# A change to a kernel

A Trainium2 kernel in raw Bass. Each change is traced through the code before it is run; then its result is given, and at the end why.

## The inputs

From the reference program:

~~~python
kernel_name = 'mk_perceiver_d2_seqx_r8_e801e3'
~~~

The reference program's inputs, by name, type and shape:

~~~text
x: float32 [1, 64, 128]
ctx_1024: float32 [1, 6272, 128]
L0_xattn_W: float32 [128, 128]
L0_xattn_b: float32 [128]
L0_attn_Wq: float32 [128, 128]
L0_attn_Wk: float32 [128, 128]
L0_attn_Wv: float32 [128, 128]
L0_attn_Wo: float32 [128, 128]
L0_attn_Wg1: float32 [128, 8]
L0_attn_Wg2: float32 [8, 128]
L0_attn_ln_w: float32 [128]
L0_attn_ln_b: float32 [128]
L0_ffn_attn_mask: bool [512, 512]
L0_ffn_Wg: float32 [128, 16]
L0_ffn_Wq: float32 [16, 128, 64]
L0_ffn_bq: float32 [16, 64]
L0_ffn_Wkv: float32 [16, 128, 128]
L0_ffn_bkv: float32 [16, 128]
L0_ffn_Wo: float32 [16, 64, 128]
L0_ffn_bo: float32 [128]
L0_ffn_ln_g: float32 [128]
L0_ffn_ln_b: float32 [128]
L1_xattn_qkv_w: float32 [384, 128]
L1_xattn_qkv_b: float32 [384]
L1_xattn_sa_out_w: float32 [128, 128]
L1_xattn_sa_out_b: float32 [128]
L1_xattn_in_proj_w: float32 [384, 128]
L1_xattn_in_proj_b: float32 [384]
L1_xattn_mha_out_w: float32 [128, 128]
L1_xattn_mha_out_b: float32 [128]
L1_xattn_lin1_w: float32 [512, 128]
L1_xattn_lin1_b: float32 [512]
L1_xattn_lin2_w: float32 [128, 512]
L1_xattn_lin2_b: float32 [128]
L1_xattn_ln1_g: float32 [128]
L1_xattn_ln1_b: float32 [128]
L1_xattn_ln2_g: float32 [128]
L1_xattn_ln2_b: float32 [128]
L1_xattn_ln3_g: float32 [128]
L1_xattn_ln3_b: float32 [128]
L1_attn_rms_w: float32 [128]
L1_attn_in_W: float32 [128, 512]
L1_attn_in_b: float32 [512]
L1_attn_conv_w: float32 [256, 4]
L1_attn_conv_b: float32 [256]
L1_attn_A_log: float32 [256, 16]
L1_attn_dbc_W: float32 [256, 48]
L1_attn_dbc_b: float32 [48]
L1_attn_dup_W: float32 [16, 256]
L1_attn_dup_b: float32 [256]
L1_attn_out_W: float32 [256, 128]
L1_attn_out_b: float32 [128]
L1_ffn_W_exp: float32 [128, 512]
L1_ffn_b_exp: float32 [512]
L1_ffn_up_weights: float32 [9, 256, 2, 2]
L1_ffn_up_bias: float32 [512]
L1_ffn_down_weights: float32 [9, 256, 2, 2]
L1_ffn_W_con: float32 [512, 128]
L1_ffn_b_con: float32 [128]
L1_ffn_down_bias: float32 [128]
~~~

## The kernel

This version passes the check below. Parts that the changes do not touch are left out, as marked.

~~~python
from contextlib import ExitStack
import numpy as np
import concourse.bass as bass
from concourse import mybir
T = 64
D = 128
M = 6272
TILES = M // D
CHUNK = 4
CHUNKS = -(-TILES // CHUNK)
HALF0 = 25
HALF1 = TILES - HALF0
H0, HD0 = 16, 8
H1, HD1 = 8, 16
PAIRS = H1 // 2
N = 16
DI = 256
FF = 512
FB = FF // D
STAGES = 9
LO = 5
RING = 4
EPS = 1e-5
RMS_EPS = 1e-6
FIRST = [("W0", D), ("ident", D), ("b0", 1), ("swap", D), ("pair_sum", D), ("stack", T), ("W0T", D)]
KV = [("WvT", D)]
MATS = [("Wq", D), ("Wk", D), ("Wv", D), ("Wg1", HD0), ("Wo", D), ("rotT", D), ("cosT", T), ("sinT", T),
# ... lines 28 to 30 left out
LATE = [("lin1T", FF), ("lin1_b", FB), ("lin2T", FB * D), ("rms_w", 1), ("in_W", 2 * DI), ("in_b", 4),
        ("conv_w", 8), ("conv_b", 2), ("A_log", 2 * N), ("dbc_W", 2 * 48), ("dup_b", 2), ("out_W", 2 * D),
        ("up_bias", FB)]
BFLY = [("exp", FF), ("conT", FF)]
PACKS = {"first": FIRST, "kv": KV, "mats": MATS, "late": LATE, "bfly": BFLY}
ROWS = ["b0", "sa_out_b", "mha_out_b", "lin2_b", "out_b", "b_con", "down_bias"]
WIDE = ["ffn_g", "ffn_b", "ln1_g", "ln1_b", "ln2_g", "ln2_b", "ln3_g", "ln3_b"]
SMALL = [("Wg2", D), ("dup_W", 2 * D), ("dt_b", 1), ("bc_b", 1), ("own", N), ("onesB", D), ("onesC", D),
         ("b_exp", 32), ("coef_lo", LO * 2 * 32), ("coef_hi", (STAGES - LO) * 2 * 16)]
def offsets(entries):
    at, out = 0, {}
    for name, width in entries:
        out[name] = (at, at + width)
        at += width
    return out, at
def build(nc, x_in, ctxT_in, ctxN_in, first_in, kv_in, mats_in, late_in, bfly_in, rows_in, wide_in, small_in, coef_in, out):
    f32 = mybir.dt.float32
    ACT = mybir.ActivationFunctionType
    ALU = mybir.AluOpType
    X = mybir.AxisListType.X
    ctx = ExitStack()
    with ctx:
        sems = {}
        def sem(name):
            if name not in sems:
                sems[name] = ctx.enter_context(nc.semaphore(name))
            return sems[name]
        def sb(name, *shape):
            return ctx.enter_context(nc.sbuf_tensor(name, list(shape), f32))
# ... lines 60 to 64 left out
        small = sb("p_small", 32, small_w)
        def of(p, name, lo=0, hi=None):
            a, b = place[p][name]
            return pack[p][:, a + lo:(a + hi if hi is not None else b)]
        def sm(name, rows):
            a, b = small_at[name]
            return small[0:rows, a:b]
        rows = sb("rows", 1, len(ROWS) * D)
        def row(name):
            i = ROWS.index(name)
            return rows[0:1, i * D:(i + 1) * D]
        wide = sb("wide", T, len(WIDE) * D)
        def wd(name):
            i = WIDE.index(name)
            return wide[:, i * D:(i + 1) * D]
        ident = of("first", "ident")
        ctxT = sb("ctxT", D, M)
        V = sb("V", D, TILES, D)
        scoresA = sb("scoresA", D, M)
        big = sb("big", D, M)
        ctxN = big[:, :].rearrange("p (t c) -> p t c", c=D)
        scores = [scoresA, big]
        pT = sb("pT", D, 4, CHUNK * D)
        coefs = sb("coefs", D, RING, 2, FF)
        x = sb("x", T, D)
        half_power = sb("half_power", T, 1)
        ones = sb("ones", 1, T)
        LN = 12
        stats, mv = sb("stats", T, 6 * LN), sb("mv", T, 2 * LN)
        var_eps, rstd = sb("var_eps", T, LN), sb("rstd", T, LN)
        norm = sb("norm", T, LN * D)
        def nm(i):
            return norm[:, i * D:(i + 1) * D]
        x1, x2, x3, x4, x5, x6 = (sb(f"x{i}", T, D) for i in range(1, 7))
        used = [0]
        def after(_name, parts, *shape):
            n = int(np.prod(shape))
            flat = V[0:parts].rearrange("p t c -> p (t c)")[:, used[0]:used[0] + n]
            used[0] += n
            assert used[0] <= M
            if len(shape) == 1:
                return flat
            names = "abc"[:len(shape)]
            return flat.rearrange(f"p ({' '.join(names)}) -> p {' '.join(names)}", **dict(zip(names, shape)))
# ... lines 109 to 119 left out
        gated, yT = sb("gated", T, D), sb("yT", D, T)
        x2b, zg, tgtT, vT, t1, z6T = sb("x2b", T, D), sb("zg", T, D), sb("tgtT", D, T), sb("vT", D, T), sb("t1", T, D), sb("z6T", D, T)
        xg, x_q, q_all = sb("xg", T, D), sb("x_q", T, D), sb("q_all", D, T)
        q_wide = sb("q_wide", D, H1, T)
        qk1 = sb("qk1", D, H1, T)
        cp1 = sb("cp1", D, PAIRS)
        max1, sum1 = sb("max1", D, PAIRS, 16), sb("sum1", D, PAIRS, 16)
        nmax1, l1, rl1 = sb("nmax1", D, PAIRS), sb("l1", D, PAIRS), sb("rl1", D, PAIRS)
        oS, ca, caT = sb("oS", D, 2, D), sb("ca", T, D), sb("caT", D, T)
        t2, z7T, x7g, x7, hT, t3, z8g, x3b = after("t2", T, D), after("z7T", D, T), after("x7g", T, D), after("x7", T, D), after("hT", D, FB, T), after("t3", T, D), after("z8g", T, D), sb("x3b", T, D)
        sq, msum, rms_h, hmT = after("sq", T, D), after("msum", T, 1), after("rms_h", T, D), after("hmT", D, T)
        pad = sb("pad", D, 2, T + 3)
        xc, tanh_xc, xs2 = after("xc", D, 2, T), after("tanh_xc", D, 2, T), after("xs2", D, 2, T)
        gT, tanh_g, gs2 = after("gT", D, 2, T), after("tanh_g", D, 2, T), after("gs2", D, 2, T)
# ... lines 134 to 143 left out
        partner = sb("partner", D, FF)
        wup, wdn = hidden["up"][STAGES % 2], after("wdn", D, FB, D)
        b_lo, b_hi = [sm("b_exp", 16), sb("b_lo", 16, 32)[:]], [sb("b_hiA", 32, 16)[:], sb("b_hiB", 32, 16)[:]]
        b_partner = sb("b_partner", 32, 32)
        beff = after("beff", D, FB)
        PS = ctx.enter_context(nc.psum_tensor("PS", [D, 8, 512], f32))
        S_BANKS, T_BANKS, O_BANKS, F_BANKS = (0, 1), (2, 3), (4, 7), (5, 6)
        def width(c):
            return min(CHUNK, TILES - CHUNK * c) * D
        STEPS = [("up", k) for k in range(STAGES)] + [("dn", k) for k in reversed(range(STAGES))]
        def by_scalar(g, c):
            return c % 2 == 1 and g < PAIRS - 1
        def ctxT_pieces(j):
            a = HALF0 * D
            return (1024 * j, min(1024 * j + 1024, a)), (a + 1024 * j, min(a + 1024 * j + 1024, M))
        def ctxN_pieces(j):
            return (8 * j, min(8 * j + 8, HALF0)), (HALF0 + 8 * j, min(HALF0 + 8 * j + 8, TILES))
        block = ctx.enter_context(nc.Block())
        @block.sync
        def _(sp):
            sp.dma_start(x[:], x_in).then_inc(sem("x_in"), 16)
            sp.dma_start(pack["first"][:], first_in).then_inc(sem("first_in"), 16)
            for j in range(4):
                for lo, hi in ctxT_pieces(j):
                    if lo < hi:
                        sp.dma_start(ctxT[:, lo:hi], ctxT_in[:, lo:hi]).then_inc(sem(f"ctxT_in{j}"), 16)
            for j in range(4):
                for lo, hi in ctxN_pieces(j):
                    if lo < hi:
                        sp.dma_start(ctxN[:, lo:hi, :], ctxN_in[:, lo:hi, :]).then_inc(sem(f"ctxN_in{j}"), 16)
                if j == 2:
                    sp.dma_start(rows[:], rows_in).then_inc(sem("rows_in"), 16)
                    sp.dma_start(pack["kv"][:], kv_in).then_inc(sem("kv_in"), 16)
            sp.dma_start(pack["mats"][:], mats_in).then_inc(sem("mats_in"), 16)
            sp.dma_start(small[:], small_in).then_inc(sem("small_in"), 16)
            sp.dma_start(pack["bfly"][:], bfly_in).then_inc(sem("bfly_in"), 16)
            sp.dma_start(wide[:], wide_in).then_inc(sem("wide_in"), 16)
            sp.dma_start(pack["late"][:], late_in).then_inc(sem("late_in"), 16)
            for i in range(2 * STAGES):
                if i >= RING:
                    sp.wait_ge(sem("coefs_used"), i - RING + 1)
                sp.dma_start(coefs[:, i % RING, :, :].rearrange("p j f -> p (j f)"), coef_in[i:i + 1, :].to_broadcast([D, 2 * FF])).then_inc(sem(f"coefs_in{i % RING}"), 16)
            sp.wait_ge(sem("x6"), 1)
            sp.dma_start(out, x6[:]).then_inc(sem("stored"), 16)
# ... lines 188 to 190 left out
            def rsqrt(i):
                pool.wait_ge(sem("var_ready"), i + 1)
                pool.tensor_tensor(rstd[:, i:i + 1], var_eps[:, i:i + 1], half_power[:], ALU.pow).then_inc(sem("rstd_ready"), 1)
            steps = [0]
            def link(ins):
                steps[0] += 1
                ins.then_inc(sem("pool_step"), 1)
                pool.wait_ge(sem("pool_step"), steps[0])
            def butterfly(dst, src, t, coef, stride):
                def half(ap, h):
                    return ap.rearrange("p (n h s) -> p n h s", h=2, s=stride)[:, :, h, :]
                for h in range(2):
                    link(pool.tensor_tensor(half(t, h), half(src, 1 - h), half(coef[:, 1, :], h), ALU.mult))
                link(pool.tensor_tensor(dst, src, coef[:, 0, :], ALU.mult))
                link(pool.tensor_tensor(dst, dst, t, ALU.add))
            stages = iter(enumerate(STEPS))
            def stage(n=1):
                for _ in range(n):
                    i, (which, k) = next(stages)
                    bufs, m = hidden[which], i % STAGES
                    pool.wait_ge(sem(f"coefs_in{i % RING}"), 16 * (i // RING + 1))
                    butterfly(bufs[(m + 1) % 2], bufs[m % 2], partner[:], coefs[:, i % RING], 1 << k)
                    pool.sem_inc(sem("coefs_used"), 1)
# ... lines 214 to 258 left out
        def _(act):
            A = act.activation
            fills = iter(range(CHUNKS))
            def fill(n=1):
                for _ in range(n):
                    c = next(fills)
                    act.wait_ge(sem("fill"), c + 1)
                    A(V[:, c * CHUNK:c * CHUNK + width(c) // D, :], PS[:, F_BANKS[c % 2], 0:width(c)].rearrange("p (t c) -> p t c", c=D),
                      ACT.Copy).then_inc(sem("fill_out"), 1)
            act.wait_ge(sem("nmax0"), 1)
            for j in range(7):
                P, w = (D, 512) if j < 6 else (T, D)
                s = scoresA[0:P, 512 * j:512 * j + w]
                A(s, s, ACT.Exp, bias=nmax0[0:P], accum_out=lsum[0:P, j:j + 1]).then_inc(sem("exp0"), 1)
            act.wait_ge(sem("nmaxM"), 1)
            A(w0[:], nmax0[:], ACT.Exp, scale=-1.0, bias=nmaxM[:]).then_inc(sem("w0"), 1)
            fill(1)
            act.wait_ge(sem("qkT"), 1)
            A(tanh_qk[:], PS[:, 0, 0:2 * T].rearrange("p (a n) -> p a n", a=2), ACT.Tanh, scale=0.5).then_inc(sem("tanh_qk"), 1)
            act.wait_ge(sem("g1"), 1)
            A(g1T[:], PS[0:HD0, 1, 0:T], ACT.Copy).then_inc(sem("g1T"), 1)
            act.wait_ge(sem("v0"), 1)
            act.wait_ge(sem("v_zero"), 1)
            for h in range(2):
                P = slice(T * h, T * h + T)
                A(v_halves[P, h, :], PS[P, 2, T * h:T * h + T], ACT.Copy).then_inc(sem("v_halves"), 1)
            act.wait_ge(sem("gate"), 1)
            A(tanh_gate[:], PS[0:T, 7, 256:256 + D], ACT.Tanh, scale=0.5).then_inc(sem("tanh_gate"), 1)
            fill(10)
            act.wait_ge(sem("v1"), 1)
            A(vT[:], PS[:, 1, 0:T], ACT.Identity, bias=of("mats", "sa_bv")).then_inc(sem("vT"), 1)
            fill(2)
            act.wait_ge(sem("late_in"), 16)
            A(expA[:].rearrange("p b n -> p (b n)"), of("late", "A_log"), ACT.Exp).then_inc(sem("expA"), 1)
            act.wait_ge(sem("b_turned"), 1)
            A(b_hi[0], PS[0:32, 7, 384:400], ACT.Copy).then_inc(sem("b_hi"), 1)
            def turned(g, c):
                n = g * CHUNKS + c
                act.wait_ge(sem("turned"), n + 1)
                if n >= 4:
                    act.wait_ge(sem("pv"), n - 3)
                A(pT[:, n % 4, 0:width(c)], PS[:, T_BANKS[n % 2], 0:width(c)], ACT.Copy).then_inc(sem("pT_act"), 1)
            for g in range(PAIRS):
                act.wait_ge(sem("nmax1"), g + 1)
                for c in range(CHUNKS + 2):
                    if c < CHUNKS:
                        s = scores[g % 2][:, 512 * c:512 * c + width(c)]
                        A(s, s, ACT.Exp, bias=nmax1[:, g:g + 1], accum_out=sum1[:, g, c:c + 1]).then_inc(sem("exp1"), 1)
                    if c >= 2 and by_scalar(g, c - 2):
                        turned(g, c - 2)
            act.wait_ge(sem("dn_turned"), 1)
            A(wdn[:, :, :], PS[:, 7, :].rearrange("p (b c) -> p b c", b=FB), ACT.Copy).then_inc(sem("wdn"), 1)
            act.wait_ge(sem("lin1_b"), 1)
            for b in (2, 3):
                A(hT[:, b, :], PS[:, 1, T * (b - 2):T * (b - 1)], ACT.Relu, bias=of("late", "lin1_b", b, b + 1)).then_inc(sem("h_act"), 1)
            act.wait_ge(sem("gate1"), 1)
            for b in range(2):
                A(gT[:, b, :], PS[:, 1, T * b:T * b + T], ACT.Identity, bias=of("late", "in_b", 2 + b, 3 + b)).then_inc(sem("gT"), 1)
            act.wait_ge(sem("gT"), 2)
            A(tanh_g[:], gT[:], ACT.Tanh, scale=0.5).then_inc(sem("tanh_g"), 1)
            act.wait_ge(sem("xc"), 1)
            A(tanh_xc[:], xc[:], ACT.Tanh, scale=0.5).then_inc(sem("tanh_xc"), 1)
            act.wait_ge(sem("dt_low"), 1)
            A(dtT[:], PS[0:N, 2, 0:T], ACT.Identity, scale=0.5, bias=sm("dt_b", N)).then_inc(sem("dtT"), 1)
            act.wait_ge(sem("zneg"), 1)
            A(ez[:], zneg[:], ACT.Exp).then_inc(sem("ez"), 1)
            act.wait_ge(sem("ez"), 1)
            A(lz[:], ez[:], ACT.Ln, bias=1.0).then_inc(sem("lz"), 1)
            for b in range(2):
                act.wait_ge(sem("dA"), b + 1)
                A(decay[:, b, :, 1:T], dA[:, b, :, 1:T], ACT.Exp, scale=-1.0).then_inc(sem("decay"), 1)
            act.wait_ge(sem("beff"), 1)
            act.wait_ge(sem("h6"), 1)
            for b in range(FB):
                A(gl6[:, b, :], PS[:, 0, T * b:T * b + T], ACT.Gelu, bias=beff[:, b:b + 1]).then_inc(sem("gelu"), 1)
        @block.vector
        def _(dve):
            steps = [0]
            def link(ins):
                steps[0] += 1
                ins.then_inc(sem("dve_step"), 1)
                dve.wait_ge(sem("dve_step"), steps[0])
            norms = [0]
            def layer_norm(src, eps=EPS):
                i = norms[0]
                norms[0] += 1
                link(dve.bn_stats(stats[:, 6 * i:6 * i + 6], src))
                link(dve.bn_aggr(mv[:, 2 * i:2 * i + 2], stats[:, 6 * i:6 * i + 6]))
                dve.tensor_scalar(var_eps[:, i:i + 1], mv[:, 2 * i + 1:2 * i + 2], eps, None, ALU.add).then_inc(sem("var_ready"), 1)
                dve.wait_ge(sem("rstd_ready"), i + 1)
                dve.tensor_scalar(nm(i), src, mv[:, 2 * i:2 * i + 1], rstd[:, i:i + 1], ALU.subtract, ALU.mult).then_inc(sem("normed"), 1)
            dve.memset(scoresA[T:D, 3072:3200], 0.0).then_inc(sem("scores_tail"), 1)
            dve.memset(cmax[T:D, 6:7], -3.0e38).then_inc(sem("cmax_tail"), 1)
            dve.memset(lsum[T:D, 6:7], 0.0).then_inc(sem("lsum_tail"), 1)
            dve.memset(v_halves[:], 0.0).then_inc(sem("v_zero"), 1)
            dve.memset(pad[:, :, 0:3], 0.0).then_inc(sem("pad_zero"), 1)
            dve.wait_ge(sem("x_in"), 16)
            layer_norm(x[:])
            dve.wait_ge(sem("norm_turned"), 1)
            dve.tensor_copy(xnT[:], PS[:, 7, 0:T].unsqueeze(1).to_broadcast([D, 2, T])).then_inc(sem("norm_columns"), 1)
            dve.wait_ge(sem("qW"), 1)
            dve.tensor_copy(qWT[:], PS[:, 7, 64:64 + T]).then_inc(sem("qWT"), 1)
            link(dve.tensor_copy(cp[:], PS[:, 7, 128:129]))
            for j in range(7):
                P, w = (D, 512) if j < 6 else (T, D)
                dve.wait_ge(sem("s0"), j + 1)
                dve.tensor_scalar(scoresA[0:P, 512 * j:512 * j + w], PS[0:P, S_BANKS[j % 2], 0:w], cp[0:P], None,
                                  ALU.add, ALU.max, accum_out=cmax[0:P, j:j + 1]).then_inc(sem("s0_out"), 1)
            dve.wait_ge(sem("s0_out"), 7)
            dve.wait_ge(sem("cmax_tail"), 1)
            dve.tensor_reduce(nmax0[:], cmax[:, 0:7], X, ALU.max, negate=True).then_inc(sem("nmax0"), 1)
            dve.wait_ge(sem("nmax_other"), 1)
            dve.tensor_tensor(nmaxM[:], PS[:, 7, 130:131], nmax0[:], ALU.min).then_inc(sem("nmaxM"), 1)
            for c in range(7):
                w = 512 if c < 6 else D
                dve.wait_ge(sem("turned0"), c + 1)
                if c >= 3:
                    dve.wait_ge(sem("pv0"), c - 2)
                dve.tensor_copy(pT[:, c % 3, 0:w], PS[:, T_BANKS[c % 2], 0:w]).then_inc(sem("pT0"), 1)
            dve.wait_ge(sem("exp0"), 7)
            dve.wait_ge(sem("lsum_tail"), 1)
# ... lines 380 to 385 left out
            dve.wait_ge(sem("pv0"), 7)
            dve.tensor_scalar(o_sc[:], PS[:, 4, 0:D], fac[:], None, ALU.mult).then_inc(sem("o_sc"), 1)
            dve.wait_ge(sem("att"), 1)
            dve.tensor_copy(attT[:], PS[:, 7, 192:192 + T]).then_inc(sem("attT"), 1)
# ... lines 390 to 397 left out
            link(dve.tensor_tensor(s2cos[:], s2[:], of("mats", "cosT").unsqueeze(1).to_broadcast([D, 2, T]), ALU.mult))
            dve.wait_ge(sem("rotated"), 1)
            link(dve.tensor_tensor(s2sin[:], PS[:, 3, 0:2 * T].rearrange("p (a n) -> p a n", a=2), of("mats", "sinT").unsqueeze(1).to_broadcast([D, 2, T]), ALU.mult))
# ... lines 401 to 403 left out
                                  of("mats", "head", 8 * h, 8 * h + 8).unsqueeze(2).to_broadcast([D, 8, T]), ALU.mult).then_inc(sem("q_heads"), 1)
            dve.wait_ge(sem("energy"), 1)
            dve.tensor_tensor(energy[:, :, :], PS[:, 0, :].rearrange("p (h n) -> p h n", h=8),
                              of("mats", "causal").unsqueeze(1).to_broadcast([D, 8, T]), ALU.mult).then_inc(sem("masked"), 1)
            dve.wait_ge(sem("tanh_gate"), 1)
            dve.wait_ge(sem("lin_att"), 1)
            link(dve.scalar_tensor_tensor(gated[:], tanh_gate[:], 1.0, PS[0:T, 1, 128:128 + D], ALU.add, ALU.mult))
            layer_norm(gated[:])
            dve.wait_ge(sem("norm_turned"), 3)
            dve.tensor_scalar(yT[:], PS[:, 4, 64:64 + T], of("mats", "ln_w"), of("mats", "ln_b"), ALU.mult, ALU.add).then_inc(sem("norm_columns"), 1)
            dve.wait_ge(sem("attn_out"), 1)
            dve.tensor_tensor(x2[:], PS[0:T, 4, 128:128 + D], x1[:], ALU.add).then_inc(sem("x2"), 1)
# ... lines 416 to 429 left out
            dve.wait_ge(sem("norm_turned"), 5)
            dve.tensor_scalar(z6T[:], PS[:, 0, 64:64 + T], of("mats", "ln1_g"), of("mats", "ln1_b"), ALU.mult, ALU.add).then_inc(sem("norm_columns"), 1)
            dve.wait_ge(sem("q1"), 1)
            for p in range(2):
                dve.tensor_scalar(q_wide[:, p, :], PS[:, 4, 256:256 + T], of("mats", "bq"), of("mats", "head1", p, p + 1), ALU.add, ALU.mult).then_inc(sem("q_wide"), 1)
            link(dve.tensor_scalar(q_all[:], PS[:, 4, 256:256 + T], of("mats", "bq"), None, ALU.add))
            dve.tensor_tensor(q_wide[:, 2:H1, :], q_all[:].unsqueeze(1).to_broadcast([D, H1 - 2, T]),
                              of("mats", "head1", 2, H1).unsqueeze(2).to_broadcast([D, H1 - 2, T]), ALU.mult).then_inc(sem("q_wide"), 1)
            for h in range(2):
                dve.wait_ge(sem("qk1"), h + 1)
                cols = slice(0, 2) if h == 0 else slice(2, H1)
                dve.tensor_copy(qk1[:, cols, :], PS[:, 2 + h, 0:(2 if h == 0 else 6) * T].rearrange("p (h n) -> p h n", n=T)).then_inc(sem("qk1_out"), 1)
                dve.tensor_copy(cp1[:, 0:1] if h == 0 else cp1[:, 1:PAIRS], PS[:, 2 + h, 480:481] if h == 0 else PS[:, 2 + h, 481:484]).then_inc(sem("cp1"), 1)
            dve.wait_ge(sem("cp1"), 2)
            def turned(g, c):
                n = g * CHUNKS + c
                dve.wait_ge(sem("turned"), n + 1)
                if n >= 4:
                    dve.wait_ge(sem("pv"), n - 3)
                dve.tensor_copy(pT[:, n % 4, 0:width(c)], PS[:, T_BANKS[n % 2], 0:width(c)]).then_inc(sem("pT_dve"), 1)
            def finish(g):
                dve.wait_ge(sem("exp1"), (g + 1) * CHUNKS)
                link(dve.reduce_sum(l1[:, g:g + 1], sum1[:, g, 0:CHUNKS], X))
                link(dve.reciprocal(rl1[:, g:g + 1], l1[:, g:g + 1]))
                dve.wait_ge(sem("pv"), (g + 1) * CHUNKS)
                if g >= 2:
                    dve.wait_ge(sem("heads"), g - 1)
                dve.tensor_copy(oS[:, g % 2, :], PS[:, O_BANKS[g % 2], 0:D]).then_inc(sem("oS"), 1)
                dve.wait_ge(sem("heads"), g + 1)
                for p in range(2):
                    P = slice(T * p, T * p + T)
                    dve.tensor_scalar(ca[:, 32 * g + HD1 * p:32 * g + HD1 * p + HD1], PS[P, 5, HD1 * p:HD1 * p + HD1],
                                      rl1[P, g:g + 1], None, ALU.mult).then_inc(sem("ca"), 1)
            for g in range(PAIRS + 1):
                for c in range(CHUNKS + 1):
                    if g < PAIRS and c < CHUNKS:
                        n = g * CHUNKS + c
                        dve.wait_ge(sem("s1"), n + 1)
                        if g >= 2 and c == 0:
                            dve.wait_ge(sem("turned"), (g - 1) * CHUNKS)
                        dve.tensor_scalar(scores[g % 2][:, 512 * c:512 * c + width(c)], PS[:, S_BANKS[n % 2], 0:width(c)], cp1[:, g:g + 1], None,
                                          ALU.add, ALU.max, accum_out=max1[:, g, c:c + 1]).then_inc(sem("s1_out"), 1)
                    if g >= 1 and c >= 1 and not by_scalar(g - 1, c - 1):
                        turned(g - 1, c - 1)
                if g < PAIRS:
                    dve.wait_ge(sem("s1_out"), (g + 1) * CHUNKS)
                    dve.tensor_reduce(nmax1[:, g:g + 1], max1[:, g, 0:CHUNKS], X, ALU.max, negate=True).then_inc(sem("nmax1"), 1)
                if g >= 1:
                    finish(g - 1)
            dve.wait_ge(sem("caT"), 1)
            dve.tensor_scalar(caT[:], PS[:, 0, 0:T], of("mats", "bv"), None, ALU.add).then_inc(sem("caT_out"), 1)
            dve.wait_ge(sem("mha"), 1)
            dve.wait_ge(sem("x_q"), 1)
            link(dve.tensor_tensor(t2[:], PS[0:T, 1, 256:256 + D], x_q[:], ALU.add))
            layer_norm(t2[:])
            dve.wait_ge(sem("late_in"), 16)
            dve.wait_ge(sem("b_columns"), 1)
            dve.tensor_tensor(beff[:], PS[:, 6, 0:FB], of("late", "up_bias"), ALU.add).then_inc(sem("beff"), 1)
            dve.wait_ge(sem("norm_turned"), 6)
            dve.tensor_scalar(z7T[:], PS[:, 2, 0:T], of("mats", "ln2_g"), of("mats", "ln2_b"), ALU.mult, ALU.add).then_inc(sem("norm_columns"), 1)
            dve.wait_ge(sem("lin1_a"), 1)
            for b in (0, 1):
                dve.tensor_scalar(hT[:, b, :], PS[:, 0, T * b:T * b + T], of("late", "lin1_b", b, b + 1), 0.0, ALU.add, ALU.max).then_inc(sem("h_dve"), 1)
            dve.wait_ge(sem("ff"), 1)
            dve.wait_ge(sem("x7"), 1)
# ... lines 495 to 505 left out
            dve.wait_ge(sem("rstd_ready"), 11)
            dve.tensor_scalar(rms_h[:], nm(9), rstd[:, 10:11], None, ALU.mult).then_inc(sem("rms_h"), 1)
            dve.wait_ge(sem("rmsT"), 1)
            dve.tensor_scalar(hmT[:], PS[:, 2, 256:256 + T], of("late", "rms_w"), None, ALU.mult).then_inc(sem("hmT"), 1)
            dve.wait_ge(sem("x_in1"), 1)
            dve.wait_ge(sem("pad_zero"), 1)
            for b in range(2):
                dve.tensor_scalar(pad[:, b, 3:3 + T], PS[:, 0, T * b:T * b + T], of("late", "in_b", b, b + 1), None, ALU.add).then_inc(sem("pad"), 1)
            dve.wait_ge(sem("pad"), 2)
            for k in range(4):
# ... lines 516 to 518 left out
                        ins = dve.tensor_scalar(xc[:, b, :], pad[:, b, 0:T], w, of("late", "conv_b", b, b + 1), ALU.mult, ALU.add)
# ... lines 520 to 535 left out
                dve.tensor_scalar(z[:, b, :], PS[:, 4, T * b:T * b + T], of("late", "dup_b", b, b + 1), None, ALU.add).then_inc(sem("z"), 1)
# ... lines 537 to 567 left out
        def _(pe):
            mm = pe.matmul
            def turn(out_, in_):
                return pe.transpose(out_, in_, ident[0:T, 0:T])
# ... lines 572 to 639 left out
            mm(PS[:, 0, T:2 * T], of("mats", "Wk"), xn1T[:, 0, :], start=True, stop=True).then_inc(sem("qkT"), 1)
            mm(PS[0:HD0, 1, 0:T], of("mats", "Wg1"), xn1T[:, 0, :], start=True, stop=True).then_inc(sem("g1"), 1)
            mm(PS[:, 2, 0:D], xn1T[:].rearrange("p a n -> p (a n)"), of("mats", "Wv"), start=True, stop=True).then_inc(sem("v0"), 1)
            pe.wait_ge(sem("s2"), 1)
            mm(PS[:, 3, 0:2 * T], of("mats", "rotT"), s2[:].rearrange("p a n -> p (a n)"), start=True, stop=True).then_inc(sem("rotated"), 1)
# ... lines 645 to 663 left out
            pe.wait_ge(sem("norm_columns"), 3)
            mm(PS[0:T, 4, 128:128 + D], yT[:], of("mats", "Wo"), start=True, stop=True).then_inc(sem("attn_out"), 1)
            fill(6)
            pe.wait_ge(sem("normed"), 6)
            turn(PS[:, 0, 0:T], nm(5)).then_inc(sem("norm_turned"), 1)
            pe.wait_ge(sem("norm_columns"), 4)
            mm(PS[:, 1, 0:T], of("mats", "saWvT"), tgtT[:], start=True, stop=True).then_inc(sem("v1"), 1)
            mm(PS[0:T, 2, 128:128 + D], ones[:], row("sa_out_b"), start=True, stop=False)
            pe.wait_ge(sem("vT"), 1)
            mm(PS[0:T, 2, 128:128 + D], vT[:], of("mats", "sa_outT"), start=False, stop=True).then_inc(sem("sa"), 1)
            fill(2)
            pe.wait_ge(sem("normed"), 7)
            turn(PS[:, 0, 64:64 + T], nm(6)).then_inc(sem("norm_turned"), 1)
            pe.wait_ge(sem("norm_columns"), 5)
            mm(PS[:, 4, 256:256 + T], of("mats", "WqT"), z6T[:], start=True, stop=True).then_inc(sem("q1"), 1)
            qw = q_wide[:].rearrange("p h n -> p (h n)")
            pe.wait_ge(sem("q_wide"), 2)
            mm(PS[:, 2, 0:2 * T], of("mats", "Wk1"), qw[:, 0:2 * T], start=True, stop=True)
            mm(PS[:, 2, 480:481], qw[:, 0:2 * T], of("mats", "bk"), start=True, stop=True).then_inc(sem("qk1"), 1)
            pe.wait_ge(sem("q_wide"), 3)
            mm(PS[:, 3, 0:6 * T], of("mats", "Wk1"), qw[:, 2 * T:], start=True, stop=True)
            for g in range(1, PAIRS):
                ins = mm(PS[:, 3, 480 + g:481 + g], qw[:, 2 * T * g:2 * T * g + 2 * T], of("mats", "bk"), start=True, stop=True)
            ins.then_inc(sem("qk1"), 1)
            pe.wait_ge(sem("qk1_out"), 1)
            def score(g, c):
                n = g * CHUNKS + c
                if n == CHUNKS:
                    pe.wait_ge(sem("qk1_out"), 2)
                if n >= 2:
                    pe.wait_ge(sem("s1_out"), n - 1)
                mm(PS[:, S_BANKS[n % 2], 0:width(c)], qk1[:, 2 * g:2 * g + 2, :].rearrange("p a n -> p (a n)"), ctxT[:, 512 * c:512 * c + width(c)],
                   start=True, stop=True).then_inc(sem("s1"), 1)
            def turn_weights(g, c):
                n = g * CHUNKS + c
                pe.wait_ge(sem("exp1"), n + 1)
                if n >= 2:
                    m = n - 2
                    even, odd = taken(m)
                    if not by_scalar(m // CHUNKS, m % CHUNKS):
                        pe.wait_ge(sem("pT_dve"), even)
                    else:
                        pe.wait_ge(sem("pT_act"), odd)
                for t in range(width(c) // D):
                    a = 512 * c + D * t
                    ins = pe.transpose(PS[:, T_BANKS[n % 2], D * t:D * t + D], scores[g % 2][:, a:a + D], ident)
                ins.then_inc(sem("turned"), 1)
            def taken(n):
                odd = sum(by_scalar(*divmod(i, CHUNKS)) for i in range(n + 1))
                return n + 1 - odd, odd
            def apply_weights(g, c):
                n = g * CHUNKS + c
                even, odd = taken(n)
                if not by_scalar(g, c):
                    pe.wait_ge(sem("pT_dve"), even)
                else:
                    pe.wait_ge(sem("pT_act"), odd)
                if g >= 2 and c == 0:
                    pe.wait_ge(sem("oS"), g - 1)
                for t in range(width(c) // D):
                    tile = CHUNK * c + t
                    ins = mm(PS[32 * t:32 * t + 32, O_BANKS[g % 2], 0:D], V[:, tile, 32 * g:32 * g + 32], pT[:, n % 4, D * t:D * t + D],
                             start=(c == 0), stop=(tile + CHUNK >= TILES))
                ins.then_inc(sem("pv"), 1)
            def heads(g):
                pe.wait_ge(sem("oS"), g + 1)
                if g:
                    pe.wait_ge(sem("ca"), 2 * g)
                mm(PS[:, 5, 0:32], oS[:, g % 2, :], of("mats", "sumsel"), start=True, stop=True).then_inc(sem("heads"), 1)
            pe.wait_ge(sem("b_lo"), 1)
            pe.transpose(PS[0:32, 7, 384:400], b_lo[LO % 2], ident[0:16, 0:16]).then_inc(sem("b_turned"), 1)
            pe.wait_ge(sem("fill_out"), CHUNKS)
            for g in range(PAIRS + 1):
                for c in range(CHUNKS + 2):
                    if g < PAIRS and c < CHUNKS:
                        score(g, c)
                    if g >= 1 and c < CHUNKS:
                        turn_weights(g - 1, c)
                    if g >= 1 and c >= 2:
                        apply_weights(g - 1, c - 2)
                if g >= 1:
                    heads(g - 1)
            pe.wait_ge(sem("ca"), 2 * PAIRS)
            turn(PS[:, 0, 0:T], ca[:]).then_inc(sem("caT"), 1)
            mm(PS[0:T, 1, 256:256 + D], ones[:], row("mha_out_b"), start=True, stop=False)
            pe.wait_ge(sem("caT_out"), 1)
            mm(PS[0:T, 1, 256:256 + D], caT[:], of("mats", "mha_outT"), start=False, stop=True).then_inc(sem("mha"), 1)
            pe.wait_ge(sem("b_up"), 1)
            b_up = b_hi[(STAGES - LO) % 2]
# ... lines 753 to 763 left out
            for b in (2, 3, 0, 1):
                ins = mm(PS[:, b // 2, T * (b % 2):T * (b % 2) + T], of("late", "lin1T", D * b, D * b + D), z7T[:], start=True, stop=True)
                if b % 2:
                    ins.then_inc(sem("lin1_b" if b == 3 else "lin1_a"), 1)
            mm(PS[0:T, 2, 128:128 + D], ones[:], row("lin2_b"), start=True, stop=False)
            pe.wait_ge(sem("h_act"), 2)
# ... lines 770 to 776 left out
            for b in range(4):
                ins = mm(PS[:, b // 2, T * (b % 2):T * (b % 2) + T], of("late", "in_W", D * b, D * b + D), hmT[:], start=True, stop=True)
                if b % 2:
                    ins.then_inc(sem("x_in1" if b == 1 else "gate1"), 1)
            pe.wait_ge(sem("xs2"), 1)
            dbc = of("late", "dbc_W").rearrange("p (b j) -> p b j", b=2)
# ... lines 783 to 818 left out
def shape_constants():
    eye = np.eye(D, dtype=np.float32)
    c = {"ident": eye, "swap": np.roll(eye, T, axis=0)}
    c["pair_sum"] = np.tile(np.eye(T, dtype=np.float32), (2, 2))
    c["stack"] = np.tile(np.eye(T, dtype=np.float32), (2, 1))
    inv = 1.0 / np.float32(10000.0) ** (np.arange(0, HD0, 2, dtype=np.float32) / np.float32(HD0))
    ang = np.arange(T, dtype=np.float32)[:, None] * inv[None, :].astype(np.float32)
    c["cosT"] = np.tile(np.cos(ang).T, (2 * H0, 1))
    c["sinT"] = np.tile(np.sin(ang).T, (2 * H0, 1))
# ... lines 828 to 835 left out
    c["sumsel"] = np.tile(np.eye(32, dtype=np.float32), (4, 1))
# ... lines 837 to 841 left out
def stage_weights(w, turned):
    f = np.arange(FF)
    out = np.empty((STAGES, 2, FF), w.dtype)
    for k in range(STAGES):
        s = 1 << k
        pair, second = (f // (2 * s)) * s + f % s, (f // s) % 2
        out[k, 0] = w[k, pair, second, second]
        i, j = (1 - second, second) if turned else (second, 1 - second)
        out[k, 1] = w[k, pair, i, j]
    return out
def kernel(**inputs):
# ... lines 853 to 856 left out
    def col(v):
        return v.reshape(-1, D).T
    def blocks(w):
        return w.reshape(-1, D, w.shape[1]).transpose(1, 0, 2).reshape(D, -1)
# ... lines 861 to 903 left out
    aps = {k: nc.dram_tensor(k, v.shape, mybir.dt.from_np(v.dtype), kind="ExternalInput").ap() for k, v in arrays.items()}
    out = nc.dram_tensor("out", (T, D), mybir.dt.float32, kind="ExternalOutput").ap()
# ... lines 906 to 909 left out
~~~

## The check

Each version is built for the chip and then run in the instruction-level simulator with its race detector on. The run must end, and the outputs must be finite and agree with the reference within bounds. A version can fail by a data race, a semaphore race, a deadlock, NaN or inf, wrong values, a read of memory that it has not written, or a refusal by the build. The simulator fills memory that was never written with NaN and refuses most reads of bytes that still belong to an earlier tile.

## Change 1, to the kernel above

~~~diff
--- before.py
+++ after.py
@@ -13,6 +13,9 @@
 H0, HD0 = 16, 8
 H1, HD1 = 8, 16
 PAIRS = H1 // 2
+HV = HD1 + 1
+STEPS1 = PAIRS * CHUNKS
+LAG = CHUNKS + 2
 N = 16
 DI = 256
 FF = 512
@@ -79,12 +82,13 @@
             return wide[:, i * D:(i + 1) * D]
         ident = of("first", "ident")
         ctxT = sb("ctxT", D, M)
-        V = sb("V", D, TILES, D)
+        V = sb("V", D, TILES * H1 * HV + 16)
+        v_parts = V[:, 0:TILES * H1 * HV].rearrange("p (t h d) -> p t h d", h=H1, d=HV)
         scoresA = sb("scoresA", D, M)
         big = sb("big", D, M)
         ctxN = big[:, :].rearrange("p (t c) -> p t c", c=D)
         scores = [scoresA, big]
-        pT = sb("pT", D, 4, CHUNK * D)
+        pT = sb("pT", D, 3, CHUNK * D)
         coefs = sb("coefs", D, RING, 2, FF)
         x = sb("x", T, D)
         half_power = sb("half_power", T, 1)
@@ -99,7 +103,7 @@
         used = [0]
         def after(_name, parts, *shape):
             n = int(np.prod(shape))
-            flat = V[0:parts].rearrange("p t c -> p (t c)")[:, used[0]:used[0] + n]
+            flat = V[0:parts, used[0]:used[0] + n]
             used[0] += n
             assert used[0] <= M
             if len(shape) == 1:
@@ -123,8 +127,10 @@
         q_wide = sb("q_wide", D, H1, T)
         qk1 = sb("qk1", D, H1, T)
         cp1 = sb("cp1", D, PAIRS)
-        max1, sum1 = sb("max1", D, PAIRS, 16), sb("sum1", D, PAIRS, 16)
-        nmax1, l1, rl1 = sb("nmax1", D, PAIRS), sb("l1", D, PAIRS), sb("rl1", D, PAIRS)
+        run_max = sb("run_max", D, 2, CHUNK, D)
+        tile_max = sb("tile_max", D, D)
+        max1, minus1, rl1 = (sb(n, D, PAIRS) for n in ("max1", "minus1", "rl1"))
+        shift_cols, shift = sb("shift_cols", D, D), sb("shift", D, 2, D)
         oS, ca, caT = sb("oS", D, 2, D), sb("ca", T, D), sb("caT", D, T)
         t2, z7T, x7g, x7, hT, t3, z8g, x3b = after("t2", T, D), after("z7T", D, T), after("x7g", T, D), after("x7", T, D), after("hT", D, FB, T), after("t3", T, D), after("z8g", T, D), sb("x3b", T, D)
         sq, msum, rms_h, hmT = after("sq", T, D), after("msum", T, 1), after("rms_h", T, D), after("hmT", D, T)
@@ -147,12 +153,13 @@
         b_partner = sb("b_partner", 32, 32)
         beff = after("beff", D, FB)
         PS = ctx.enter_context(nc.psum_tensor("PS", [D, 8, 512], f32))
-        S_BANKS, T_BANKS, O_BANKS, F_BANKS = (0, 1), (2, 3), (4, 7), (5, 6)
+        S_BANKS, T_BANKS, O_BANKS, F_BANKS = (0, 1, 6, 2), (2, 3), (4, 7), (5, 6)
         def width(c):
             return min(CHUNK, TILES - CHUNK * c) * D
         STEPS = [("up", k) for k in range(STAGES)] + [("dn", k) for k in reversed(range(STAGES))]
-        def by_scalar(g, c):
-            return c % 2 == 1 and g < PAIRS - 1
+        def chunk1(n):
+            g, c = divmod(n, CHUNKS)
+            return scores[g % 2][:, 512 * c:512 * c + width(c)]
         def ctxT_pieces(j):
             a = HALF0 * D
             return (1024 * j, min(1024 * j + 1024, a)), (a + 1024 * j, min(a + 1024 * j + 1024, M))
@@ -263,7 +270,7 @@
                 for _ in range(n):
                     c = next(fills)
                     act.wait_ge(sem("fill"), c + 1)
-                    A(V[:, c * CHUNK:c * CHUNK + width(c) // D, :], PS[:, F_BANKS[c % 2], 0:width(c)].rearrange("p (t c) -> p t c", c=D),
+                    A(v_parts[:, c * CHUNK:c * CHUNK + width(c) // D, :, 0:HD1], PS[:, F_BANKS[c % 2], 0:width(c)].rearrange("p (t h d) -> p t h d", h=H1, d=HD1),
                       ACT.Copy).then_inc(sem("fill_out"), 1)
             act.wait_ge(sem("nmax0"), 1)
             for j in range(7):
@@ -292,20 +299,15 @@
             A(expA[:].rearrange("p b n -> p (b n)"), of("late", "A_log"), ACT.Exp).then_inc(sem("expA"), 1)
             act.wait_ge(sem("b_turned"), 1)
             A(b_hi[0], PS[0:32, 7, 384:400], ACT.Copy).then_inc(sem("b_hi"), 1)
-            def turned(g, c):
-                n = g * CHUNKS + c
-                act.wait_ge(sem("turned"), n + 1)
-                if n >= 4:
-                    act.wait_ge(sem("pv"), n - 3)
-                A(pT[:, n % 4, 0:width(c)], PS[:, T_BANKS[n % 2], 0:width(c)], ACT.Copy).then_inc(sem("pT_act"), 1)
-            for g in range(PAIRS):
-                act.wait_ge(sem("nmax1"), g + 1)
-                for c in range(CHUNKS + 2):
-                    if c < CHUNKS:
-                        s = scores[g % 2][:, 512 * c:512 * c + width(c)]
-                        A(s, s, ACT.Exp, bias=nmax1[:, g:g + 1], accum_out=sum1[:, g, c:c + 1]).then_inc(sem("exp1"), 1)
-                    if c >= 2 and by_scalar(g, c - 2):
-                        turned(g, c - 2)
+            for n in range(STEPS1 + LAG):
+                if n < STEPS1:
+                    act.wait_ge(sem("s1"), n + 1)
+                    if n >= 2 * CHUNKS:
+                        act.wait_ge(sem("pv"), n - 2 * CHUNKS + 1)
+                    A(chunk1(n), PS[:, S_BANKS[n % 4], 0:width(n % CHUNKS)], ACT.Copy).then_inc(sem("s1_out"), 1)
+                if n >= LAG:
+                    act.wait_ge(sem("shifted"), n - LAG + 1)
+                    A(chunk1(n - LAG), chunk1(n - LAG), ACT.Exp).then_inc(sem("exp1"), 1)
             act.wait_ge(sem("dn_turned"), 1)
             A(wdn[:, :, :], PS[:, 7, :].rearrange("p (b c) -> p b c", b=FB), ACT.Copy).then_inc(sem("wdn"), 1)
             act.wait_ge(sem("lin1_b"), 1)
@@ -347,6 +349,8 @@
                 dve.tensor_scalar(var_eps[:, i:i + 1], mv[:, 2 * i + 1:2 * i + 2], eps, None, ALU.add).then_inc(sem("var_ready"), 1)
                 dve.wait_ge(sem("rstd_ready"), i + 1)
                 dve.tensor_scalar(nm(i), src, mv[:, 2 * i:2 * i + 1], rstd[:, i:i + 1], ALU.subtract, ALU.mult).then_inc(sem("normed"), 1)
+            dve.memset(v_parts[:, :, :, HD1:HV], 1.0).then_inc(sem("v_ones"), 1)
+            dve.memset(V[:, TILES * H1 * HV:], 0.0).then_inc(sem("v_ones"), 1)
             dve.memset(scoresA[T:D, 3072:3200], 0.0).then_inc(sem("scores_tail"), 1)
             dve.memset(cmax[T:D, 6:7], -3.0e38).then_inc(sem("cmax_tail"), 1)
             dve.memset(lsum[T:D, 6:7], 0.0).then_inc(sem("lsum_tail"), 1)
@@ -441,41 +445,47 @@
                 dve.tensor_copy(qk1[:, cols, :], PS[:, 2 + h, 0:(2 if h == 0 else 6) * T].rearrange("p (h n) -> p h n", n=T)).then_inc(sem("qk1_out"), 1)
                 dve.tensor_copy(cp1[:, 0:1] if h == 0 else cp1[:, 1:PAIRS], PS[:, 2 + h, 480:481] if h == 0 else PS[:, 2 + h, 481:484]).then_inc(sem("cp1"), 1)
             dve.wait_ge(sem("cp1"), 2)
-            def turned(g, c):
-                n = g * CHUNKS + c
-                dve.wait_ge(sem("turned"), n + 1)
-                if n >= 4:
-                    dve.wait_ge(sem("pv"), n - 3)
-                dve.tensor_copy(pT[:, n % 4, 0:width(c)], PS[:, T_BANKS[n % 2], 0:width(c)]).then_inc(sem("pT_dve"), 1)
-            def finish(g):
-                dve.wait_ge(sem("exp1"), (g + 1) * CHUNKS)
-                link(dve.reduce_sum(l1[:, g:g + 1], sum1[:, g, 0:CHUNKS], X))
-                link(dve.reciprocal(rl1[:, g:g + 1], l1[:, g:g + 1]))
-                dve.wait_ge(sem("pv"), (g + 1) * CHUNKS)
-                if g >= 2:
-                    dve.wait_ge(sem("heads"), g - 1)
-                dve.tensor_copy(oS[:, g % 2, :], PS[:, O_BANKS[g % 2], 0:D]).then_inc(sem("oS"), 1)
-                dve.wait_ge(sem("heads"), g + 1)
-                for p in range(2):
-                    P = slice(T * p, T * p + T)
-                    dve.tensor_scalar(ca[:, 32 * g + HD1 * p:32 * g + HD1 * p + HD1], PS[P, 5, HD1 * p:HD1 * p + HD1],
-                                      rl1[P, g:g + 1], None, ALU.mult).then_inc(sem("ca"), 1)
-            for g in range(PAIRS + 1):
-                for c in range(CHUNKS + 1):
-                    if g < PAIRS and c < CHUNKS:
-                        n = g * CHUNKS + c
-                        dve.wait_ge(sem("s1"), n + 1)
-                        if g >= 2 and c == 0:
-                            dve.wait_ge(sem("turned"), (g - 1) * CHUNKS)
-                        dve.tensor_scalar(scores[g % 2][:, 512 * c:512 * c + width(c)], PS[:, S_BANKS[n % 2], 0:width(c)], cp1[:, g:g + 1], None,
-                                          ALU.add, ALU.max, accum_out=max1[:, g, c:c + 1]).then_inc(sem("s1_out"), 1)
-                    if g >= 1 and c >= 1 and not by_scalar(g - 1, c - 1):
-                        turned(g - 1, c - 1)
-                if g < PAIRS:
-                    dve.wait_ge(sem("s1_out"), (g + 1) * CHUNKS)
-                    dve.tensor_reduce(nmax1[:, g:g + 1], max1[:, g, 0:CHUNKS], X, ALU.max, negate=True).then_inc(sem("nmax1"), 1)
-                if g >= 1:
-                    finish(g - 1)
+            def by_tile(ap):
+                return ap.rearrange("p (t q) -> p t q", q=D)
+            for n in range(STEPS1 + LAG + 4):
+                g, c = divmod(n, CHUNKS)
+                if n < STEPS1:
+                    dve.wait_ge(sem("s1_out"), n + 1)
+                    if c:
+                        dve.wait_ge(sem("run_max"), n)
+                    w = width(c) // D
+                    m = run_max[:, g % 2, 0:w, :]
+                    if c == 0:
+                        dve.tensor_copy(m, by_tile(chunk1(n))).then_inc(sem("run_max"), 1)
+                    else:
+                        dve.tensor_tensor(m, m, by_tile(chunk1(n)), ALU.max).then_inc(sem("run_max"), 1)
+                    if c == CHUNKS - 1:
+                        dve.wait_ge(sem("run_max"), n + 1)
+                        dve.tensor_reduce(tile_max[:], run_max[:, g % 2].rearrange("p t q -> p q t"), X, ALU.max).then_inc(sem("tile_max"), 1)
+                if n >= LAG and n < STEPS1 + LAG:
+                    m = n - LAG
+                    dve.wait_ge(sem("shift"), m // CHUNKS + 1)
+                    t = by_tile(chunk1(m))
+                    dve.tensor_tensor(t, t, shift[:, m // CHUNKS % 2:m // CHUNKS % 2 + 1, :].to_broadcast([D, width(m % CHUNKS) // D, D]), ALU.add).then_inc(sem("shifted"), 1)
+                if c == 0 and 1 <= g <= PAIRS:
+                    dve.wait_ge(sem("max_turned"), g)
+                    link(dve.tensor_reduce(max1[:, g - 1:g], PS[:, 3, 0:D], X, ALU.max))
+                    link(dve.tensor_scalar(minus1[:, g - 1:g], max1[:, g - 1:g], cp1[:, g - 1:g], -1.0, ALU.add, ALU.mult))
+                    dve.tensor_scalar(shift_cols[:], minus1[:, g - 1:g].to_broadcast([D, D]), cp1[:, g - 1:g], None, ALU.add).then_inc(sem("shift_cols"), 1)
+                if c == 1 and 1 <= g <= PAIRS:
+                    dve.wait_ge(sem("shift_rows"), g)
+                    dve.tensor_copy(shift[:, (g - 1) % 2, :], PS[:, 3, D:2 * D]).then_inc(sem("shift"), 1)
+                done, late = divmod(n - LAG - CHUNKS, CHUNKS)
+                if 0 <= done < PAIRS and late == 1:
+                    dve.wait_ge(sem("pv"), (done + 1) * CHUNKS)
+                    dve.tensor_copy(oS[:, done % 2, :], PS[:, O_BANKS[done % 2], 0:D]).then_inc(sem("oS"), 1)
+                if 0 <= done < PAIRS and late == 3:
+                    dve.wait_ge(sem("heads"), done + 1)
+                    link(dve.reciprocal(rl1[:, done:done + 1], PS[:, 5, HD1:HV]))
+                    for p in range(2):
+                        P = slice(T * p, T * p + T)
+                        a = 2 * HD1 * done + HD1 * p
+                        dve.tensor_scalar(ca[:, a:a + HD1], PS[P, 5, 0:HD1], rl1[P, done:done + 1], None, ALU.mult).then_inc(sem("ca"), 1)
             dve.wait_ge(sem("caT"), 1)
             dve.tensor_scalar(caT[:], PS[:, 0, 0:T], of("mats", "bv"), None, ALU.add).then_inc(sem("caT_out"), 1)
             dve.wait_ge(sem("mha"), 1)
@@ -686,63 +696,52 @@
                 ins = mm(PS[:, 3, 480 + g:481 + g], qw[:, 2 * T * g:2 * T * g + 2 * T], of("mats", "bk"), start=True, stop=True)
             ins.then_inc(sem("qk1"), 1)
             pe.wait_ge(sem("qk1_out"), 1)
-            def score(g, c):
-                n = g * CHUNKS + c
+            def score(n):
+                g, c = divmod(n, CHUNKS)
                 if n == CHUNKS:
                     pe.wait_ge(sem("qk1_out"), 2)
-                if n >= 2:
-                    pe.wait_ge(sem("s1_out"), n - 1)
-                mm(PS[:, S_BANKS[n % 2], 0:width(c)], qk1[:, 2 * g:2 * g + 2, :].rearrange("p a n -> p (a n)"), ctxT[:, 512 * c:512 * c + width(c)],
-                   start=True, stop=True).then_inc(sem("s1"), 1)
-            def turn_weights(g, c):
-                n = g * CHUNKS + c
-                pe.wait_ge(sem("exp1"), n + 1)
-                if n >= 2:
-                    m = n - 2
-                    even, odd = taken(m)
-                    if not by_scalar(m // CHUNKS, m % CHUNKS):
-                        pe.wait_ge(sem("pT_dve"), even)
-                    else:
-                        pe.wait_ge(sem("pT_act"), odd)
+                if n >= 4:
+                    pe.wait_ge(sem("s1_out"), n - 3)
                 for t in range(width(c) // D):
                     a = 512 * c + D * t
-                    ins = pe.transpose(PS[:, T_BANKS[n % 2], D * t:D * t + D], scores[g % 2][:, a:a + D], ident)
-                ins.then_inc(sem("turned"), 1)
-            def taken(n):
-                odd = sum(by_scalar(*divmod(i, CHUNKS)) for i in range(n + 1))
-                return n + 1 - odd, odd
-            def apply_weights(g, c):
-                n = g * CHUNKS + c
-                even, odd = taken(n)
-                if not by_scalar(g, c):
-                    pe.wait_ge(sem("pT_dve"), even)
-                else:
-                    pe.wait_ge(sem("pT_act"), odd)
+                    ins = mm(PS[:, S_BANKS[n % 4], D * t:D * t + D], ctxT[:, a:a + D], qk1[:, 2 * g:2 * g + 2, :].rearrange("p a n -> p (a n)"), start=True, stop=True)
+                ins.then_inc(sem("s1"), 1)
+            def apply_weights(n):
+                g, c = divmod(n, CHUNKS)
+                pe.wait_ge(sem("exp1"), n + 1)
                 if g >= 2 and c == 0:
                     pe.wait_ge(sem("oS"), g - 1)
-                for t in range(width(c) // D):
-                    tile = CHUNK * c + t
-                    ins = mm(PS[32 * t:32 * t + 32, O_BANKS[g % 2], 0:D], V[:, tile, 32 * g:32 * g + 32], pT[:, n % 4, D * t:D * t + D],
-                             start=(c == 0), stop=(tile + CHUNK >= TILES))
+                for p in range(2):
+                    for t in range(width(c) // D):
+                        tile = CHUNK * c + t
+                        a = (tile * H1 + 2 * g + p) * HV
+                        ins = mm(PS[32 * t:32 * t + 32, O_BANKS[g % 2], T * p:T * p + T], V[:, a:a + 32], chunk1(n)[:, D * t + T * p:D * t + T * p + T],
+                                 start=(c == 0), stop=(tile + CHUNK >= TILES))
                 ins.then_inc(sem("pv"), 1)
-            def heads(g):
-                pe.wait_ge(sem("oS"), g + 1)
-                if g:
-                    pe.wait_ge(sem("ca"), 2 * g)
-                mm(PS[:, 5, 0:32], oS[:, g % 2, :], of("mats", "sumsel"), start=True, stop=True).then_inc(sem("heads"), 1)
             pe.wait_ge(sem("b_lo"), 1)
             pe.transpose(PS[0:32, 7, 384:400], b_lo[LO % 2], ident[0:16, 0:16]).then_inc(sem("b_turned"), 1)
             pe.wait_ge(sem("fill_out"), CHUNKS)
-            for g in range(PAIRS + 1):
-                for c in range(CHUNKS + 2):
-                    if g < PAIRS and c < CHUNKS:
-                        score(g, c)
-                    if g >= 1 and c < CHUNKS:
-                        turn_weights(g - 1, c)
-                    if g >= 1 and c >= 2:
-                        apply_weights(g - 1, c - 2)
-                if g >= 1:
-                    heads(g - 1)
+            pe.wait_ge(sem("v_ones"), 2)
+            for n in range(STEPS1 + LAG + 4):
+                g, c = divmod(n, CHUNKS)
+                if n < STEPS1:
+                    score(n)
+                if LAG < n <= STEPS1 + LAG:
+                    apply_weights(n - LAG - 1)
+                if c == 0 and 1 <= g <= PAIRS:
+                    pe.wait_ge(sem("tile_max"), g)
+                    if g >= 2:
+                        pe.wait_ge(sem("shift"), g - 1)
+                    pe.transpose(PS[:, 3, 0:D], tile_max[:], ident).then_inc(sem("max_turned"), 1)
+                if c == 1 and 1 <= g <= PAIRS:
+                    pe.wait_ge(sem("shift_cols"), g)
+                    mm(PS[:, 3, D:2 * D], shift_cols[:], ident, start=True, stop=True).then_inc(sem("shift_rows"), 1)
+                done, late = divmod(n - LAG - CHUNKS, CHUNKS)
+                if 0 <= done < PAIRS and late == 2:
+                    pe.wait_ge(sem("oS"), done + 1)
+                    if done:
+                        pe.wait_ge(sem("ca"), 2 * done)
+                    mm(PS[:, 5, 0:32], oS[:, done % 2, :], of("mats", "sumsel"), start=True, stop=True).then_inc(sem("heads"), 1)
             pe.wait_ge(sem("ca"), 2 * PAIRS)
             turn(PS[:, 0, 0:T], ca[:]).then_inc(sem("caT"), 1)
             mm(PS[0:T, 1, 256:256 + D], ones[:], row("mha_out_b"), start=True, stop=False)
~~~

### Trace

1. Hunks in order.
 - Constants: `HV` = 17, `STEPS1` = 4·13 = 52, `LAG` = 15.
 - `V` becomes flat, 49·136+16 = 6680 floats, with the view `v_parts`. `pT` goes from 4 slots to 3.
 - `after` slices flat `V`.
 - `max1`/`sum1`/`nmax1`/`l1` give way to `run_max`, `tile_max`, `max1`, `minus1`, `shift_cols`, `shift`.
 - `S_BANKS` becomes (0, 1, 6, 2). `by_scalar` goes and `chunk1` arrives.
 - ACT fill writes 16 of every 17 columns.
 - ACT loop: copies scores out of PSUM (`s1_out`), then Exp in place (`exp1`).
 - DVE: two memsets (`v_ones`), then a new loop with `run_max`, `tile_max`, `shifted`, `shift_cols`, `shift`, `oS`, `ca`.
 - PE: transposed scores, no weight turns, `apply_weights` per head, and max/shift transposes in bank 3.

2. Space. `V` +408 floats, `pT` −512, old statistics −128, `run_max` +1024, the three shift/max tiles +512. Net +1304 floats, 5216 bytes per partition. The pack widths and several buffers are left out, so no total can be formed.

3. `V` coverage. Fill writes columns 0:16 of each group of 17, the memset writes column 16, and the tail memset writes 6664:6680. The largest read starts at (48·8+7)·17 = 6647 and ends at 6679, within 6680. PE waits `fill_out` 13 and `v_ones` 2. No unwritten byte is read. The 15 extra columns are finite junk that lands on output rows 17 to 31 and is not used.

4. Mathematics of the shift. `tile_max` [key, q] is transposed into bank 3 and reduced to a maximum per q. `minus1` is −(max+cp1), and `shift_cols` adds cp1 back, giving −max. The matmul with `ident` yields rows holding −max[q] on every partition. The constant cp1 cancels in softmax. Column 16 of the result is the sum, and `rl1` is its reciprocal. The algebra holds.

5. Can the new loop deadlock?
 - n=12: DVE forms `tile_max` 1.
 - n=13: PE scores 13 (`s1_out` 10), then transposes.
 - n=14: `shift_rows`, then DVE copies `shift` 1.
 - n=15: DVE shifts chunk 0 after `s1_out` 16; ACT issues copy 15 before Exp 0.
 - n=16: PE applies chunk 0.
 - n=26: ACT needs `pv` 1, met at PE trip 16.
 - n=29: DVE needs `pv` 13, reached at PE trip 28.
 - End: PE applies chunk 51 at n=67; the last `oS` is at 68, heads at 69, `ca` at 70, and the range ends at 70. Every wait is met.

6. Reuse of the SBUF buffers. Chunk n overwrites chunk n−26 after `pv` ≥ n−25. `tile_max` is rewritten at n=25, after DVE waited `max_turned` 1. `shift_cols` is rewritten at n=26, after `shift_rows` 1. `oS` slot 0 is rewritten for group 2 after `heads` 1. `run_max` read-after-write has waits. The line `if n >= 2 * CHUNKS:` closes the chunk case.

7. Bank 3. `pe.transpose(PS[:, 3, 0:D]...` waits `shift` g−1 from the second group on, and the row matmul waits `shift_cols`. DVE's last `cp1` read of bank 3 precedes the first `tile_max` on the in-order DVE queue. Ordered.

8. Banks 0, 1, 6. From n=4, `pe.wait_ge(sem("s1_out"), n - 3)` protects the slot used four steps back. Bank 6 was a fill bank, and `fill_out` 13 covers it.

9. Bank 2 at its first use, n=3: is it free? Earlier, PE put `PS[:, 2, 0:2 * T]` and `PS[:, 2, 480:481]` there. DVE reads them in two instructions: a copy into `qk1` that increments `qk1_out`, and then `dve.tensor_copy(cp1[:, 0:1] ..., PS[:, 2 + h, 480:481] ...)`, which increments `cp1`. PE's only DVE wait between is `pe.wait_ge(sem("qk1_out"), 1)`, met by the first copy.

10. Scores 0 to 3 have no `s1_out` wait, since n < 4. Score 3 uses `S_BANKS[3]` = 2, and its t=3 matmul writes columns 384:512, which include 480. `b_lo` is not incremented by any shown DVE instruction and `fill_out` is ACT's; the `v_ones` increments come from DVE's first instructions. `qk1_out` 2 is waited for only at n=13. `cp1` is waited for only by DVE. Nothing orders the `cp1` read before the write.

11. Did the old code have this order? There, scores used banks 0 and 1, and bank 2 was first rewritten by `turn_weights`, behind `exp1`, `nmax1` and `s1_out`, all after DVE's `cp1` wait. The change removed that chain. The `cp1` copy normally runs soon after the `qk1` copy, so the values may survive, but that is timing. The Trainium skill's PSUM page requires guarding by bank × quadrant, even for different addresses; here the address itself overlaps.

12. Accumulation in `apply_weights`. For c=0 the code issues p=0, t=0..3 with `start=(c == 0)` into columns 0:64, then p=1 with start into columns 64:128 of the same bank and the same quadrants. By the PSUM page of the Trainium skill, a start clears the written bits of the whole bank in the quadrants it touches. So the p=1 starts clear p=0's bits. At c=1, p=0 without start finds its bits clear and overwrites.

13. Result: even heads lose tiles 0 to 3, in numerator and sum alike, in every group. Tiles 4 to 48 then accumulate properly; odd heads are whole. On a chip the output stays finite but averages 45 of 49 tiles for half the heads, and so is wrong on every schedule.

14. Operand legality: fp32 throughout, `tensor_tensor` takes SBUF inputs only, ACT copies PSUM to SBUF, and output partitions 32t are column-tile starts. `reciprocal` reads one PSUM input. Nothing is refused on these lines.

15. Weighing. Two faults stand. The bank-2 write of score 3 against the `cp1` read is unordered on every schedule and comes at the loop's start. The lost even-head partial sums come later. With the race detector on, the forecast is a data race first, with wrong values as the second candidate if the detector does not report the well-separated pair.

Verdict before the run: it fails with a data race (chance of passing: 4 in 100).

### Result

The version failed with a data race.

~~~text
PsumBankConflict: PSUM bank conflict (core 0): PE WRITE(PS) and the earlier DVE READ(PS) both use PSUM bank 2, partitions 0-31, and nothing orders them: the earlier instruction is DVE instruction #83 and engine PE is only synchronized with DVE instructions through #82.
Prior Instruction I-895 : DVE TensorCopy out=[dt.float32@cp1_set:[[4, 128], [1, 1]]] in=[dt.float32@PS_set+1504:[[4096, 128], [1, 1]]]  update:S[cp1]++1
Current Instruction I-1641 :  PE Matmult out=[dt.float32@PS_set+1024:[[4096, 128], [1, 128]]] in=[dt.float32@qk1_set:[[512, 128], [1, 128]], dt.float32@ctxT_set+1536:[[6272, 128], [1, 128]]] start_tensor_calc=True stop_tensor_calc=True tile_size=(128, 128) tile_position=(0, 0) 
~~~

## Trying a fix

Steps 9 and 10 found this: instruction #83 reads `PS_set+1504`, column 480 of bank 2; score 3 (`ctxT_set+1536`) writes `PS_set+1024`, its t=0 columns. PE knows DVE through #82 only. PE must wait for `cp1` 1. Steps 12 and 13's cleared sums need one start per quadrant.

~~~diff
--- before.py
+++ after.py
@@ -697,4 +697,5 @@
             ins.then_inc(sem("qk1"), 1)
             pe.wait_ge(sem("qk1_out"), 1)
+            pe.wait_ge(sem("cp1"), 1)
             def score(n):
                 g, c = divmod(n, CHUNKS)
@@ -717,5 +718,5 @@
                         a = (tile * H1 + 2 * g + p) * HV
                         ins = mm(PS[32 * t:32 * t + 32, O_BANKS[g % 2], T * p:T * p + T], V[:, a:a + 32], chunk1(n)[:, D * t + T * p:D * t + T * p + T],
-                                 start=(c == 0), stop=(tile + CHUNK >= TILES))
+                                 start=(c == 0 and p == 0), stop=(tile + CHUNK >= TILES))
                 ins.then_inc(sem("pv"), 1)
             pe.wait_ge(sem("b_lo"), 1)
~~~

The `cp1` read now precedes every score, and DVE reaches that increment without needing PE's scores, so no cycle arises. The p=0 start clears each quadrant of the output bank; the p=1 matmuls then overwrite their own columns once and accumulate. Bank 3 stays covered by `tile_max`. The remaining risks are the simulator's view of a group opened without its own start, and left-out lines that the first fault hid. Chance of passing: 84 in 100.

The patched version stopped with an error in the simulator.

~~~text
RuntimeError: I-1873: start=False matmul into PS outside an open accumulation group in that PSUM bank (none started, already stopped, or the data belongs to another group): missing start=True?
~~~

### A second try, on top of the first

The run shows the first fault is gone and the patch fell short: start was narrowed to p=0, stop was not. The message names a `start=False` matmul into `PS` and offers three reasons; it gives no bank. Counting the printed PE waits and matmuls from score 3 likely makes I-1873 the p=1, t=1 matmul of chunk 11. There `tile` is 45, so `stop=(tile + CHUNK >= TILES)` holds, 45 + 4 against 49. The p=0 matmul of that tile, issued first into the same bank and quadrant, already stopped the shared group; p=1 then continues a closed one. Tiles 46 to 48 would repeat it. As p=0 opens the group and p=1 is issued last, only p=1 may stop it.

~~~diff
--- before.py
+++ after.py
@@ -718,5 +718,5 @@
                         a = (tile * H1 + 2 * g + p) * HV
                         ins = mm(PS[32 * t:32 * t + 32, O_BANKS[g % 2], T * p:T * p + T], V[:, a:a + 32], chunk1(n)[:, D * t + T * p:D * t + T * p + T],
-                                 start=(c == 0 and p == 0), stop=(tile + CHUNK >= TILES))
+                                 start=(c == 0 and p == 0), stop=(p == 1 and tile + CHUNK >= TILES))
                 ins.then_inc(sem("pv"), 1)
             pe.wait_ge(sem("b_lo"), 1)
~~~

Each quadrant's group now opens at p=0 of chunk 0 and closes at p=1 of its last tile, 45, 46, 47 or 48, and nothing else starts in that bank between. The p=1 matmuls of chunk 0 appear to have been accepted, since the count places I-1873 later. DVE reads the bank after `pv` 13. What remains is a simulator that wants p=0 columns stopped themselves, or a later race in lines not yet reached. Chance of passing: 85 in 100.

The patched version passed the check.

The run confirms the three hunks together: the `cp1` wait, one start and one late stop per quadrant; none was proven alone, and the patched version was not run on a chip. The wait and the start cure their faults; the stop hunk corrects where the group closes and changes no sum, so by itself it only satisfies the simulator's rule on groups. The wait stands earlier than it must: scores 0 to 2 and the `b_turned` transpose now wait for a read that only score 3 must follow.

## Why change 1 failed

The deciding rule is the Trainium skill's PSUM rule, enforced by the first message: two engines on one bank × quadrant must be ordered, even at different addresses. In the passing kernel scores used banks 0 and 1, and bank 2 was rewritten by `turn_weights` behind `exp1`, hence `nmax1`, hence DVE work after the `cp1` copies. `S_BANKS` = (0, 1, 6, 2) took that chain away. A chip is exposed too: overlapping accesses raise an error and can return wrong data. Whether they would overlap in time was not run.

The second run showed a rule of the simulator: a matmul with `start=False`, as issued here, needs an open group in its bank, in a quadrant that it writes. Both heads share one group per quadrant, so the first matmul issued there opens it and the last closes it. A stop flag has no observable effect on a chip, while a second start clears the first head's written bits.

The trace in hindsight. The forecast was right, and steps 9 and 10 decided it.

Step 9 is false in "PE's only DVE wait between is": `q_wide` 3 and `v_ones` 2 are also waited for between. DVE increments both before the `cp1` copy, so neither orders it.

Step 10 picked the t=3 matmul; the message stops at t=0, a bank conflict without address overlap.

Steps 12 and 13 named a second fault, the p=1 starts clearing p=0's bits. It was not reached, as the race stopped the version first. The patched version has one start per quadrant.

Step 12 looked at the start flags alone. The stop flags showed only after the first try, when p=0 closed the group that p=1 had still to add to.

The first result settles step 15's doubt whether the detector reports the pair.

To carry over. When a rotation of PSUM banks gains a bank that another engine has used before, check that the first write to it is ordered after the last of that engine's accesses in the quadrants written, not just after an earlier one. When two sums in disjoint columns are open at once in one bank and quadrant, let the first matmul there start the group and the last one stop it.
